# A change to a kernel

A Trainium2 kernel in raw Bass. Each change is traced through the code before it is run; then its result is given, and at the end why.

## The inputs

From the reference program:

~~~python
kernel_name = 'mk_adaln_ffn_d2_seqx_r4_2b4a86'
~~~

The reference program's inputs, by name, type and shape:

~~~text
x: float32 [2, 1024, 256]
fside_16xSxS_0: float32 [16, 1024, 1024]
cond_64: float32 [2, 64]
mask_BxS_bk0: bool [2, 1024]
L0_cond_g_in: float32 [256]
L0_cond_null_attn_bias: float32 [16]
L0_cond_Wq: float32 [256, 1024]
L0_cond_Wkv: float32 [256, 128]
L0_cond_Wo: float32 [1024, 256]
L0_cond_g_out: float32 [256]
L0_ffn_norm_weight: float32 [256]
L0_ffn_router_weight: float32 [16, 256]
L0_ffn_router_bias: float32 [16]
L0_ffn_fc1_weight: float32 [16, 1024, 256]
L0_ffn_fc1_bias: float32 [16, 1024]
L0_ffn_fc2_weight: float32 [16, 256, 1024]
L0_ffn_fc2_bias: float32 [16, 256]
L1_cond_wt: float32 [8, 256]
L1_cond_wg: float32 [8, 64]
L1_cond_w_gate: float32 [8, 256, 128]
L1_cond_w_up: float32 [8, 256, 128]
L1_cond_w_down: float32 [8, 128, 256]
L1_cond_sw_gate: float32 [256, 256]
L1_cond_sw_up: float32 [256, 256]
L1_cond_sw_down: float32 [256, 256]
L1_ffn_w_router: float32 [256, 8]
L1_ffn_w1: float32 [8, 256, 1024]
L1_ffn_b1: float32 [8, 1024]
L1_ffn_w2: float32 [8, 1024, 256]
L1_ffn_b2: float32 [8, 256]
~~~

## The kernel

This version passes the check below. Parts that the changes do not touch are left out, as marked.

~~~python
from contextlib import ExitStack
import concourse.bass as bass
from concourse import mybir
P = 128
F32 = mybir.dt.float32
I32 = mybir.dt.int32
U32 = mybir.dt.uint32
U8 = mybir.dt.uint8
F32R = mybir.dt.float32r
HIGH = -4096
ALU = mybir.AluOpType
ACT = mybir.ActivationFunctionType
AX = mybir.AxisListType.X
ds = bass.ds
B, N, D = 2, 1024, 256
KD = D // P
T = B * N // P
QT = N // P
H, DH = 16, 64
E0, F0 = 16, 1024
# ... lines 21 to 25 left out
ROW = D + E0
# ... lines 27 to 38 left out
def bcast(ap, n):
    return ap.unsqueeze(2).to_broadcast([ap.shape[0], ap.shape[1], n])
def repeat(ap, n):
    return ap.unsqueeze(1).to_broadcast([ap.shape[0], n, ap.shape[1]])
def done(n):
    return n + 1
def moe_kernel(nc, x, bias, cond, condT, mask, g_in, null_bias, wq, wkv, wo, g_out, norm_w, rw, rb,
               w1, b1, w2, b2, wt, wg, wgate, wup, wdown, wr, v1, c1, v2, c2, out, upto="end"):
    with ExitStack() as ctx:
        def sem(name):
            return ctx.enter_context(nc.semaphore(name))
# ... lines 50 to 55 left out
        table = dram("table", (B * N + P, ROW))
# ... lines 57 to 70 left out
        w_in = [sem(f"w_in{u}") for u in range(RING)]
        consts_done = sem("consts_done")
        x_in = sem("x_in")
# ... lines 74 to 76 left out
        def load_expert_at(eng, w1t, w2t, e, u):
            eng.dma_start(w1_sb[:, u], w1t[ds(e, 1)].rearrange("a (k p) f -> p (a k) f", p=P)).then_inc(w_in[u], 16)
            eng.dma_start(w2_sb[:, u], w2t[ds(e, 1)].rearrange("a (c p) d -> p (a c) d", p=P)).then_inc(w_in[u], 16)
# ... lines 80 to 93 left out
        lg_all = sb("lg", [P, T + 1, E0], into=mid)
        LT_all = sb("LT", [E0, B * N + P], into=mid)
        lg, LT = lg_all[:, 0:T], LT_all[:, 0:B * N]
        wq_in, wo_in = sem("wq_in"), sem("wo_in")
# ... lines 98 to 123 left out
        att_in, mask_in, moments, rooted, zeroed, acc0_zero, mask_step, pool_step = [
            sem(n) for n in ("att_in", "mask_in", "moments", "rooted", "zeroed", "acc0_zero", "mask_step", "pool_step")]
        ATT_LOADS = 12
        with nc.Block() as block:
            @block.sync
            def _(sp):
# ... lines 130 to 145 left out
                sp.dma_start(acc0.rearrange("(t p) d -> p t d", p=P), repeat(zrow[:], T)).then_inc(acc0_zero, 16)
            @block.gpsimd
            def _(pool):
# ... lines 149 to 160 left out
                pool.affine_select(out=window[:], in_=window[:], compare_op=ALU.is_ge, fill=HIDE, base=N - P,
                                   pattern=[[-1, 2 * N - P]], channel_multiplier=1).then_inc(pool_step, 1)
            @block.vector
            def _(dve):
                dve.wait_ge(mask_in, 16)
                dve.tensor_reduce(anylive[:], mask8[0:1, :].rearrange("p (b t k) -> p b t k", b=B, k=P),
                                  AX, ALU.max).then_inc(mask_step, 1)
# ... lines 168 to 171 left out
                dve.tensor_reduce(startf[:], anylive[:], AX, ALU.min).then_inc(mask_step, 1)
                dve.wait_ge(mask_step, 3)
                dve.tensor_scalar(start[:], startf[:], float(QT), None, ALU.add).then_inc(mask_step, 1)
                dve.tensor_scalar(hide[:], mask8[:], 1.0, -HIDE, ALU.subtract, ALU.mult).then_inc(mask_step, 1)
                dve.wait_ge(mask_step, 5)
        def live_tiles(eng, name, on_tile, on_keys=None, after=None):
            nq, nk = eng.alloc_register(name + "_nq"), eng.alloc_register(name + "_nk")
            eng.reg_mov(nq, 0)
            eng.reg_mov(nk, 0)
            with eng.Fori(0, B) as b:
                first = eng.value_load(start[0:1, ds(b, 1)], min_val=0, max_val=QT)
                with eng.If(first < QT):
                    with eng.Fori(first, QT) as qt:
                        if on_tile:
                            on_tile(b, qt, eng.snap(nq))
                        if on_keys:
                            with eng.Fori(first, qt + 1) as kt:
                                on_keys(b, qt, kt, eng.snap(nq), eng.snap(nk))
                                eng.reg_add(nk, nk, 1)
                        if after:
                            after(b, qt, eng.snap(nq), eng.snap(nk))
                        eng.reg_add(nq, nq, 1)
            return nq
        with ExitStack() as ph:
# ... lines 196 to 203 left out
            nv2_ready, nv2_turned, nv2_kept, unseen_done = [sem(n) for n in ("nv2_ready", "nv2_turned", "nv2_kept", "unseen_done")]
            stats_done, xn_row, xn_t, xn_col, xn_kept, kv_done, kv_kept = [
                sem(n) for n in ("stats_done", "xn_row", "xn_t", "xn_col", "xn_kept", "kv_done", "kv_kept")]
            with nc.Block() as block:
# ... lines 208 to 213 left out
                def _(pool):
                    def tile(b, qt, n):
                        pool.wait_ge(xn_col, 2 * n + 2)
                        pool.tensor_tensor(held[:, 0:1], ones[:, 0:1], ones[:, 0:1], ALU.mult)
                        pool.tensor_copy(xnT[:, :, ds(b * N + qt * P, P)], xcol[:]).then_inc(xn_kept, 1)
                    live_tiles(pool, "pool_kv", tile)
                @block.vector
                def _(dve):
# ... lines 222 to 227 left out
                    def tile_stats(b, qt, n):
                        t = b * QT + qt
                        dve.bn_stats(stats[:, ds(t, 1)].rearrange("p a s -> p (a s)"),
                                     x_sb[:, ds(t, 1)].rearrange("p a d -> p (a d)")).then_inc(stats_done, 1)
                    tiles = live_tiles(dve, "dve_stats", tile_stats)
                    dve.wait_ge(stats_done, done(dve.snap(tiles)))
# ... lines 234 to 237 left out
                    def tile(b, qt, n):
                        t = b * QT + qt
                        dve.wait_ge(xn_t, done(n))
                        dve.tensor_scalar(xrow[:], x_sb[:, ds(t, 1)].rearrange("p a d -> p (a d)"),
                                          mom[:, MEAN, ds(t, 1)], mom[:, RSTD, ds(t, 1)],
                                          ALU.subtract, ALU.mult).then_inc(xn_row, 1)
# ... lines 244 to 247 left out
                def _(act):
                    act.wait_ge(att_in, 16 * ATT_LOADS)
                    act.activation(nv2[:], repeat(nv[:], 2), ACT.Copy).then_inc(nv2_ready, 1)
                    act.wait_ge(nv2_turned, 1)
                    act.activation(nv2T[:], pn[:, 0:P], ACT.Copy).then_inc(nv2_kept, 1)
                    act.wait_ge(moments, 8)
                    act.activation(mom[:, TMQ], mom[:, TMP], ACT.Sqrt).then_inc(rooted, 1)
                    for half in range(2):
                        rows = slice(half * DH, (half + 1) * DH)
                        act.activation(nk2[rows, half:half + 1], nkT[rows, 0:1], ACT.Copy)
                    def tile(b, qt, n):
                        act.wait_ge(xn_t, done(n + 1))
                        act.wait_ge(xn_kept, done(n))
                        for k in range(KD):
                            act.activation(xcol[:, k], pt[:, k * P:(k + 1) * P], ACT.Copy, scale=gcol[:, k:k + 1]).then_inc(xn_col, 1)
                        act.wait_ge(kv_done, n + 1)
                        act.activation(kT[:, ds(b * N + qt * P, P)], pk[:, 0:P], ACT.Copy).then_inc(kv_kept, 1)
                        act.activation(v_sb[:, ds(b * QT + qt, 1)].rearrange("p a d -> p (a d)"), pv[:, 0:DH],
                                       ACT.Copy).then_inc(kv_kept, 1)
# ... lines 267 to 292 left out
        with ExitStack() as ph:
            bias_sb = sb("bias_sb", [P, 2, H, P], into=ph)
            sc = sb("sc", [P, H, P], into=ph)
# ... lines 296 to 298 left out
            qT = sb("qT", [P, FC, P], into=ph)
            kblk = sb("kblk", [P, P], into=ph)
            vblk = sb("vblk", [P, DH], into=ph)
            comb = sb("comb", [P, P], into=ph)
            st = sb("st", [P, 8, H], into=ph)
            MAX, LEN, TMAX, NEG, DIF, ALPHA, RS, RL = range(8)
            yr = sb("yr", [P, D], into=ph)
            row = sb("row", [P, D], into=ph)
            col = sb("col", [P, KD, P], into=ph)
            st6 = sb("st6", [P, 6], into=ph)
            mv = sb("mv", [P, 8], into=ph)
            lgr = sb("lgr", [P, E0], into=ph)
            pS = ps("pS", [P, 4, 512], ph)
            pT = ps("pT", [P, 2, 512], ph)
# ... lines 313 to 327 stand in the diff
                if len(tile.shape) == 2:
                    return tile.rearrange("p (a i r) -> p a r i", a=2, r=2)[:, g // 2, g % 2]
                return tile.rearrange("p (a i r) k -> p a r i k", a=2, r=2)[:, g // 2, g % 2]
            def heads(g):
                return [8 * (g // 2) + g % 2 + 2 * i for i in range(4)]
            with nc.Block() as block:
                @block.sync
                def _(sp):
                    for s in (bias_in, pv_done, bias_ready, row_out, k_step, k_done):
                        sp.sem_inc(s, 1)
                    sp.sem_inc(ot_done, 2)
                    for s in (o_ready, ot_ready, ot_high):
                        sp.sem_inc(s, 1)
                    sp.sem_inc(sc_ready, 5)
                    def keys(b, qt, kt, nq, nk):
                        sp.wait_ge(bias_in, done(nk * 16))
                        sp.wait_ge(sc_ready, done(nk * 4))
                        sp.dma_start(bias_sb[:, ds(nk % 2, 1)].rearrange("p a h k -> p (a h) k"),
                                     bias[:, ds(qt * P, P), ds(kt * P, P)].rearrange("h q k -> q h k")).then_inc(bias_in, 16)
# ... lines 347 to 350 left out
                def _(pool):
                    def keys(b, qt, kt, nq, nk):
                        pool.wait_ge(pv_done, done(nk * 4))
                        pool.wait_ge(bias_ready, done(nk * 4))
                        pool.tensor_tensor(comb[:], window[:, ds((kt - qt + QT - 1) * P, P)],
                                           hide[:, ds(b * N + kt * P, P)], ALU.add).then_inc(comb_ready, 1)
                        pool.tensor_copy(kblk[:], kT[:, ds(b * N + kt * P, P)]).then_inc(staged, 1)
                        pool.tensor_copy(vblk[:], v_sb[:, ds(b * QT + kt, 1)].rearrange("p a d -> p (a d)")).then_inc(staged, 1)
                        pool.wait_ge(comb_ready, nk + 1)
                        pool.wait_ge(bias_in, done(nk * 16 + 16))
                        for g in range(4):
                            part = by_bank(bias_sb[:, ds(nk % 2, 1)].rearrange("p a h k -> p (a h) k"), g)
                            pool.tensor_tensor(part, part, repeat(comb[:], 4), ALU.add).then_inc(bias_ready, 1)
                    live_tiles(pool, "pool_att", None, keys)
                @block.tensor
                def _(pe):
                    def project(n):
                        pe.wait_ge(o_ready, n + 1)
                        for c in range(FC):
                            ins = pe.transpose(pT[:, c // 4, (c % 4) * P:(c % 4 + 1) * P],
                                               O[:, 2 * c:2 * c + 2].rearrange("p h d -> p (h d)"), ident[:])
                            if c % 4 == 3:
                                ins.then_inc(ot_done, 1)
                        pe.wait_ge(ot_ready, n + 1)
                        pe.wait_ge(ot_high, n + 1)
                        for c in range(FC):
                            ins = pe.matmul(pO[:, 0, 0:D], OT[:, c], wo_sb[:, c], start=(c == 0), stop=(c == FC - 1))
                        ins.then_inc(o_proj, 1)
                    def logits(n):
                        pe.wait_ge(f_step, n * FSTEP + FSTEP)
                        for k in range(KD):
                            ins = pe.transpose(pT[:, 0, k * P:(k + 1) * P], row[:, k * P:(k + 1) * P], ident[:])
                        ins.then_inc(row_turned, 1)
                        pe.wait_ge(col_ready, n + 1)
                        for k in range(KD):
                            ins = pe.matmul(pT[:, 1, 0:E0], col[:, k], rw_sb[:, k], start=(k == 0), stop=(k == KD - 1))
# ... lines 387 to 407 stand in the diff
                            at = (h % 2) * DH
                            ins = pe.matmul(pS[:, 2 * (h // 8) + h % 2, (h % 8 // 2) * P:(h % 8 // 2 + 1) * P],
                                            qT[at:at + DH, h // 2], kblk[at:at + DH, :], start=True, stop=True)
                            if h % 8 >= 6:
                                ins.then_inc(s_done, 1)
# ... lines 413 to 419 stand in the diff
                                ins = pe.transpose(pT[:, g % 2, i * P:(i + 1) * P], sc[:, h], ident[:])
                            ins.then_inc(t_done, 1)
                        def weigh(g):
                            pe.wait_ge(pt_ready, nk * 4 + g + 1)
                            for i, h in enumerate(heads(g)):
                                ins = pe.matmul(pO[:, h // 8, (h % 8) * DH:(h % 8 + 1) * DH], PT[:, g % 2, i], vblk[:],
                                                start=True, stop=True)
                            ins.then_inc(pv_done, 1)
                        turn(0)
                        for g in range(1, 4):
                            turn(g)
# ... lines 431 to 437 stand in the diff
                    act.reg_mov(last, T)
                    def roots(n):
                        for m, at in enumerate((9, 22)):
                            act.wait_ge(f_step, n * FSTEP + at)
                            act.activation(mv[:, 6:7], mv[:, 5:6], ACT.Sqrt).then_inc(f_root, 1)
                    def columns(n):
                        act.wait_ge(row_turned, n + 1)
                        act.activation(col[:].rearrange("p k t -> p (k t)"), pT[:, 0, 0:D], ACT.Copy).then_inc(col_ready, 1)
# ... lines 446 to 468 stand in the diff
                                               accum_out=st[:, RS, h:h + 1]).then_inc(p_ready, 1)
                        def keep(g):
                            act.wait_ge(t_done, nk * 4 + g + 1)
                            if g >= 2:
                                act.wait_ge(pv_done, done(nk * 4 + g - 1))
                            act.activation(PT[:, g % 2].rearrange("p h q -> p (h q)"), pT[:, g % 2], ACT.Copy).then_inc(pt_ready, 1)
                        exps(0)
                        for g in range(1, 4):
                            exps(g)
                            keep(g - 1)
                        act.activation(st[:, ALPHA], st[:, DIF], ACT.Exp).then_inc(alpha_ready, 1)
                        keep(3)
                    def after(b, qt, nq, nk):
                        act.wait_ge(ot_done, nq * 2 + 4)
# ... lines 483 to 491 stand in the diff
                def _(dve):
                    def moments_of(at, rows):
                        dve.bn_stats(st6[:], rows).then_inc(f_step, 1)
                        dve.wait_ge(f_step, at + 1)
                        dve.tensor_tensor(mv[:, 1:2], st6[:, 1:2], st6[:, 4:5], ALU.add).then_inc(f_step, 1)
                        dve.tensor_tensor(mv[:, 2:3], st6[:, 1:2], st6[:, 4:5], ALU.subtract).then_inc(f_step, 1)
                        dve.tensor_tensor(mv[:, 4:5], st6[:, 2:3], st6[:, 5:6], ALU.add).then_inc(f_step, 1)
                        dve.wait_ge(f_step, at + 4)
                        dve.tensor_scalar(mv[:, 0:1], mv[:, 1:2], 0.5, None, ALU.mult).then_inc(f_step, 1)
                        dve.tensor_tensor(mv[:, 3:4], mv[:, 2:3], mv[:, 2:3], ALU.mult).then_inc(f_step, 1)
                        dve.tensor_scalar(mv[:, 5:6], mv[:, 4:5], 1.0 / D, EPS, ALU.mult, ALU.add).then_inc(f_step, 1)
                        dve.wait_ge(f_step, at + 7)
                    last = dve.alloc_register("dve_last")
                    dve.reg_mov(last, T)
                    def turned(n):
                        dve.wait_ge(ot_done, 2 * n + 1)
                        dve.tensor_copy(OT[:, 0:FC // 2].rearrange("p c q -> p (c q)"), pT[:, 0]).then_inc(ot_ready, 1)
                    def norms(n, heads_done, keep):
                        at = n * FSTEP
                        dve.wait_ge(o_proj, heads_done)
                        dve.tensor_copy(yr[:], pO[:, 0, 0:D]).then_inc(f_step, 1)
                        dve.wait_ge(f_step, at + 1)
                        moments_of(at + 1, yr[:])
                        dve.scalar_tensor_tensor(mv[:, 5:6], mv[:, 3:4], 0.25, mv[:, 5:6], ALU.mult, ALU.add).then_inc(f_step, 1)
                        dve.wait_ge(f_root, n * 2 + 1)
                        dve.reciprocal(mv[:, 7:8], mv[:, 6:7]).then_inc(f_step, 1)
                        dve.wait_ge(f_step, at + 10)
                        dve.tensor_scalar(yr[:], yr[:], mv[:, 0:1], mv[:, 7:8], ALU.subtract, ALU.mult).then_inc(f_step, 1)
                        dve.wait_ge(f_step, at + 11)
                        dve.tensor_tensor(yr[:], yr[:], go_b[:], ALU.mult).then_inc(f_step, 1)
                        dve.wait_ge(f_step, at + 12)
                        moments_of(at + 12, yr[:])
                        dve.tensor_tensor(mv[:, 4:5], mv[:, 0:1], mv[:, 0:1], ALU.mult).then_inc(f_step, 1)
                        dve.scalar_tensor_tensor(mv[:, 5:6], mv[:, 3:4], 0.25, mv[:, 5:6], ALU.mult, ALU.add).then_inc(f_step, 1)
                        dve.wait_ge(f_step, at + 21)
                        dve.tensor_tensor(mv[:, 5:6], mv[:, 5:6], mv[:, 4:5], ALU.add).then_inc(f_step, 1)
                        dve.wait_ge(f_root, n * 2 + 2)
                        dve.reciprocal(mv[:, 7:8], mv[:, 6:7]).then_inc(f_step, 1)
                        dve.wait_ge(f_step, at + 23)
                        dve.wait_ge(row_out, done(n * 16))
                        dve.scalar_tensor_tensor(row[:], yr[:], mv[:, 7:8], nw_b[:], ALU.mult, ALU.mult).then_inc(f_step, 1)
                        dve.wait_ge(lg_done, n + 1)
                        dve.tensor_tensor(lgr[:], pT[:, 1, 0:E0], rb_b[:], ALU.add).then_inc(lg_row, 1)
                        dve.wait_ge(lg_row, n + 1)
# ... lines 536 to 547 stand in the diff
                                          ALU.mult).then_inc(lt_kept, 1)
# ... lines 549 to 555 stand in the diff
                        dve.tensor_copy(O[:], repeat(nv[:], H)).then_inc(q_step, 1)
                    def keys(b, qt, kt, nq, nk):
                        at = nk * KSTEP
                        dve.wait_ge(q_step, nq * QSTEP + 3)
                        dve.wait_ge(k_done, done(nk * 2))
                        dve.wait_ge(k_step, done(at))
                        mine = [[by_bank(st[:, n], g) for n in range(8)] for g in range(4)]
                        def put(step, ins):
                            ins.then_inc(k_step, 1)
                        def add(g):
                            dve.wait_ge(bias_ready, done(nk * 4 + g + 1))
                            dve.wait_ge(s_done, nk * 4 + g + 1)
                            dve.tensor_tensor(by_bank(sc[:], g), pS[:, g].rearrange("p (i k) -> p i k", k=P),
                                              by_bank(bias_sb[:, ds(nk % 2, 1)].rearrange("p a h k -> p (a h) k"), g),
                                              ALU.add).then_inc(sc_ready, 1)
                        def largest(g, step):
                            dve.wait_ge(sc_ready, done(nk * 4 + g + 5))
                            put(step, dve.tensor_reduce(mine[g][TMAX], by_bank(sc[:], g), AX, ALU.max))
# ... lines 574 to 585 stand in the diff
                            put(step + 1, dve.tensor_scalar(mine[g][NEG], mine[g][TMAX], -1.0, None, ALU.mult))
                        add(0)
                        largest(0, 1)
                        add(1)
                        joined(0, 2, 1)
                        largest(1, 3)
                        shifts(0, 4, 2)
                        add(2)
                        joined(1, 6, 3)
                        largest(2, 7)
                        shifts(1, 8, 6)
                        add(3)
# ... lines 598 to 616 stand in the diff
                            dve.tensor_tensor(mine, mine, pO[:, half], ALU.add).then_inc(k_done, 1)
                    def after(b, qt, nq, nk):
                        dve.wait_ge(k_done, done(nk * 2))
                        dve.wait_ge(k_step, done(nk * KSTEP))
                        dve.reciprocal(st[:, RL], st[:, LEN]).then_inc(q_step, 1)
# ... lines 622 to 630 stand in the diff
        with ExitStack() as picked:
            b1_sb = sb("b1_sb", [P, E0, FC], into=picked)
            b2_sb = sb("b2_sb", [P, E0, D], into=picked)
            with ExitStack() as ph:
                top = sb("top", [P, 2, T], into=ph)
                chunk = sb("chunk", [P, 2, CW], into=ph)
                best = sb("best", [P, CAP], into=ph)
                pick = sb("pick", [P, CAP], U32, into=ph)
                pickf = sb("pickf", [P, CAP], into=ph)
                lists = sb("lists", [E0, CPE, CAP], into=ph)
                merge = sb("merge", [E0, 2, CPE // 2, CAP], into=ph)
                least = sb("least", [E0, 1], into=ph)
                lowest = sb("lowest", [P, 1], into=ph)
                test = sb("test", [P, 2, CAP], into=ph)
                num = sb("num", [P, 8], into=ph)
                GREATER, EQUAL, LEFT, TAKEN, FIRST, BASE = range(6)
                place = sb("place", [P, 3, CAP], into=ph)
                hot = sb("hot", [P, E0, CAP], into=ph)
# ... lines 649 to 652 left out
                spread = sb("spread", [E0, P], into=ph)
# ... lines 654 to 658 left out
                soft, soft_exp, gates_out, step, e_in, chunk_in, lists_in, pe_step, c_step = [
                    sem(n) for n in ("soft", "soft_exp", "gates_out", "pick_step", "e_in", "chunk_in", "lists_in",
# ... lines 661 to 663 left out
                with nc.Block() as block:
                    @block.sync
                    def _(sp):
                        sp.dma_start(chunk[:, 0], LT[:].rearrange("e (c k) -> e c k", c=CPE)).then_inc(chunk_in, 16)
# ... lines 668 to 670 left out
                        sp.dma_start(table[0:B * N, D:ROW].rearrange("(t p) e -> p t e", p=P), lg[:]).then_inc(gates_out, 16)
                        sp.wait_ge(step, SORTED)
# ... lines 673 to 677 left out
                    def _(pool):
                        pool.memset(spread[:], 0.0).then_inc(c_step, 1)
                        pool.affine_select(out=same[:].rearrange("p (e c) -> p e c", c=CPE), in_=ones[:].rearrange("p (e c) -> p e c", c=CPE),
                                           compare_op=ALU.is_ge, fill=0.0, base=0, pattern=[[-CPE, E0], [0, CPE]],
                                           channel_multiplier=1).then_inc(c_step, 1)
                        pool.wait_ge(c_step, 2)
                        pool.affine_select(out=same[:].rearrange("p (e c) -> p e c", c=CPE), in_=same[:].rearrange("p (e c) -> p e c", c=CPE),
                                           compare_op=ALU.is_ge, fill=0.0, base=CPE - 1, pattern=[[CPE, E0], [0, CPE]],
                                           channel_multiplier=-1).then_inc(c_step, 1)
                        pool.affine_select(out=spread[:].rearrange("p (e c) -> p e c", c=CPE), in_=spread[:].rearrange("p (e c) -> p e c", c=CPE),
                                           compare_op=ALU.not_equal, fill=1.0, base=0, pattern=[[-1, E0], [0, CPE]],
# ... lines 689 to 697 left out
                    def _(dve):
                        dve.tensor_reduce(top[:, 0], lg[:], AX, ALU.max).then_inc(soft, 1)
                        dve.wait_ge(soft, 1)
                        dve.tensor_tensor(lg[:], lg[:], bcast(top[:, 0], E0), ALU.subtract).then_inc(soft, 1)
                        dve.wait_ge(soft_exp, 1)
                        dve.tensor_reduce(top[:, 0], lg[:], AX, ALU.add).then_inc(soft, 1)
# ... lines 704 to 706 left out
                        dve.tensor_tensor(lg[:], lg[:], bcast(top[:, 1], E0), ALU.mult).then_inc(soft, 1)
                        steps = [0]
                        def put(ins):
                            steps[0] += 1
                            ins.then_inc(step, 1)
                        def link(ins):
                            put(ins)
                            dve.wait_ge(step, steps[0])
                        dve.wait_ge(chunk_in, 16)
                        for r in range(CAP // 8):
# ... lines 717 to 719 left out
                            put(dve.max_index(pick[:, now], best[:, now], at))
# ... lines 721 to 723 left out
                        while many > 1:
# ... lines 725 to 729 left out
                            while w and many > 1:
                                view = [merge[:, n, 0:many].rearrange("e j (b r w) -> e (j b) r w", r=2, w=w) for n in (side, 1 - side)]
                                put(dve.tensor_tensor(view[1][:, :, 0], view[0][:, :, 0], view[0][:, :, 1], ALU.max))
# ... lines 733 to 735 left out
                        link(dve.tensor_reduce(least[:], merge[:, 0, 0], AX, ALU.min))
                        table_steps.append(steps[0])
                        put(dve.tensor_copy(pickf[:], pick[:]))
# ... lines 739 to 741 left out
                        put(dve.tensor_scalar(test[:, 0], best[:], lowest[:, 0:1], None, ALU.is_gt))
                        link(dve.tensor_scalar(test[:, 1], best[:], lowest[:, 0:1], None, ALU.is_equal))
                        link(dve.tensor_reduce(num[:, GREATER:EQUAL + 1], test[:], AX, ALU.add))
# ... lines 745 to 749 left out
                        link(dve.tensor_tensor(num[:, LEFT:LEFT + 1], num[:, LEFT:LEFT + 1], pn[:, 3:4], ALU.subtract))
# ... lines 751 to 757 left out
                        link(dve.tensor_scalar(place[:, 0], slots[:], num[:, FIRST:FIRST + 1], None, ALU.subtract))
# ... lines 759 to 763 left out
                        put(dve.tensor_copy(pickT[:], pv[:, P:2 * P]))
# ... lines 765 to 776 left out
                    def _(act):
                        act.wait_ge(soft, 2)
                        act.activation(lg[:], lg[:], ACT.Exp).then_inc(soft_exp, 1)
                    @block.tensor
                    def _(pe):
# ... lines 782 to 784 left out
                        pe.wait_ge(step, least_set)
                        pe.matmul(pn[:, 0:1], spread[:], least[:], start=True, stop=True).then_inc(pe_step, 1)
                        pe.wait_ge(step, counted_at)
                        pe.matmul(pn[:, 2:3], same[:], num[:, GREATER:GREATER + 1], start=True, stop=True)
                        pe.matmul(pn[:, 3:4], earlier[:], num[:, EQUAL:EQUAL + 1], start=True, stop=True).then_inc(pe_step, 1)
                        pe.wait_ge(step, taken_at)
                        pe.matmul(pn[:, 4:5], earlier[:], num[:, TAKEN:TAKEN + 1], start=True, stop=True).then_inc(pe_step, 1)
                        pe.transpose(pv[:, P:2 * P], pickf[:], ident[:])
                        pe.wait_ge(step, placed)
# ... lines 794 to 799 left out
                        for e in range(E0):
                            if e % 4 == 0:
                                pe.wait_ge(step, hot_set - 3 + e // 4)
# ... lines 803 to 807 left out
            def expert_phase(tag, src, width, dst, out_width, gidx, sidx, gates, from_row, b1t, b2t, w1t, w2t,
                             experts, act_fn, counts):
                with ExitStack() as ph:
# ... lines 811 to 820 left out
                    (gathered, turned, xt_ready, fc1_done, gelu_done, fc2_done, y_read, yg_ready, scattered, gi_set,
                     si_set, spare_set) = [sem(f"{tag}_{n}") for n in names]
# ... lines 823 to 843 left out
                    with nc.Block() as block:
# ... lines 845 to 857 left out
                        def _(pool):
                            def gather(j, n):
                                pool.tensor_copy(gi[:], gidx[:, ds(j, 1)] if not isinstance(j, int) else gidx[:, j:j + 1]).then_inc(gi_set, 1)
# ... lines 861 to 870 left out
                            def body(j, e, u):
# ... lines 872 to 878 left out
                                pool.tensor_copy(si[:], sidx[:, ds(j, 1)]).then_inc(si_set, 1)
# ... lines 880 to 911 left out
                        def _(act):
                            def body(j, e, u):
                                act.wait_ge(fc2_done, done(j))
                                for c in range(FC):
                                    if c % 4 == 0:
                                        act.wait_ge(fc1_done, j * 2 + c // 4 + 1)
                                    act.activation(hT[:, c], pH[:, c // 4, (c % 4) * P:(c % 4 + 1) * P], act_fn,
                                                   bias=b1t[:, ds(e, 1), c]).then_inc(gelu_done, 1)
                            per_block(act, "act", body)
                        @block.vector
                        def _(dve):
# ... lines 923 to 932 left out
                            def body(j, e, u):
# ... lines 934 to 937 left out
                                dve.tensor_tensor(yt[:], pY[:, 0:D], b2t[:, ds(e, 1)].rearrange("p a d -> p (a d)"), ALU.add).then_inc(y_read, 1)
# ... lines 939 to 954 left out
        lg = sb("lg2", [P, T, E1], into=late)
# ... lines 956 to 965 left out
        late_const = sem("late_const")
        c_late = sem("c_late")
        acc1_set = sem("acc1_set")
        x_split, x_kept = sem("x_split"), sem("x_kept")
# ... lines 970 to 992 left out
        cw_in = [sem(f"cw_in{u}") for u in range(2)]
# ... lines 994 to 1000 left out
        class Logits:
            def __init__(self, tag, ph, rows, router, banks, cond_bias=None, shared=None):
# ... lines 1003 to 1006 left out
                self.row_ready, self.turned, self.low_ready, self.high_ready, self.lg_done, self.lt_ready, self.back = [
                    sem(tag + n) for n in ("row_ready", "turned", "low_ready", "high_ready", "lg_done", "lt_ready", "back")]
            def pe_logits(self, pe, c):
# ... lines 1010 to 1014 left out
                ins.then_inc(self.lg_done, 1)
# ... lines 1016 to 1044 left out
            def scalar(self, act, between=None):
                def keep(c):
                    act.wait_ge(self.lg_done, c + 1)
# ... lines 1048 to 1051 left out
                for c in range(NCH):
                    act.wait_ge(self.turned, 2 * c + 1)
                    act.activation(x1T[:, 0, c * CH:(c + 1) * CH], self.pt[:, c % 2, 0], ACT.Copy).then_inc(self.low_ready, 1)
# ... lines 1055 to 1062 left out
        with ExitStack() as ph:
# ... lines 1064 to 1073 left out
            y_out = sem("y_out")
            pc = low_banks[:, 3]
            sums_in = [sem(f"f_sums_in{c}") for c in range(NCH)]
            f_in, f_step, cond_done, cond_kept, f_exp = [
                sem(f"f_{n}") for n in ("in", "step", "cond_done", "cond_kept", "exp")]
# ... lines 1079 to 1088 left out
            w_kept, w_split, up_done, ga_ready, lk_ready, hid_ready, hi_ready, lo_ready, down_done, acc_done = [
                sem(f"d_{n}") for n in ("w_kept", "w_split", "up_done", "ga_ready", "lk_ready",
# ... lines 1091 to 1108 left out
            def rest_of_weights(pool, e, u):
                pool.wait_ge(w_kept, e + 1)
                pool.tensor_tensor(cparts[:, u, 1], cw[:, u], cparts[:, u, 0], ALU.subtract).then_inc(w_split, 1)
            def gated_pool(pool):
                def body(e, s, u, c, last):
# ... lines 1114 to 1117 left out
                    pool.tensor_tensor(hidl[:, c % 2], hid[:, c % 2], hidh[:, c % 2], ALU.subtract).then_inc(lo_ready, 1)
# ... lines 1119 to 1152 left out
            def gated_scalar(act):
                def keep(u, e, arrived):
                    act.wait_ge(cw_in[u], arrived)
                    act.activation(cparts[:, u, 0], cw[:, u], ACT.Copy).then_inc(w_kept, 1)
                def body(e, s, u, c, last):
                    act.wait_ge(up_done, s + 1)
                    act.wait_ge(lk_ready, s)
                    act.activation(ga[:], pG[:, c % 2], ACT.Copy).then_inc(ga_ready, 1)
# ... lines 1161 to 1165 left out
                    act.activation(hidh[:, c % 2], hid[:, c % 2], ACT.Copy).then_inc(hi_ready, 1)
                    if isinstance(s, int) and s == 0:
                        act.wait_ge(f_step, 3 * NCH + 3)
                        act.activation(lg[:], lg[:], ACT.Exp, scale=0.5).then_inc(f_exp, 1)
# ... lines 1170 to 1193 left out
            with nc.Block() as block:
                @block.sync
                def _(sp):
# ... lines 1197 to 1210 left out
                    sp.dma_start(acc1[0:B * N, :].rearrange("(t p) d -> p t d", p=P), x_sb[:]).then_inc(acc1_set, 16)
                    sp.wait_ge(late_const, 2)
                    sp.dma_start(acc1[B * N:B * N + WIDE, :].rearrange("(s p) d -> p s d", p=SUB),
                                 repeat(zpad[0:SUB], NSUB)).then_inc(acc1_set, 16)
# ... lines 1215 to 1229 left out
                def _(dve):
                    steps = [0]
                    def link(ins):
                        steps[0] += 1
                        ins.then_inc(f_step, 1)
                        dve.wait_ge(f_step, steps[0])
                    def low_part(c):
                        at = slice(CH * c, CH * c + CH)
                        dve.wait_ge(x_kept, c + 1)
                        dve.tensor_tensor(xparts[:, 1, :, at], x1T[:, :, at], xparts[:, 0, :, at], ALU.subtract).then_inc(x_split, 1)
# ... lines 1240 to 1293 left out
                def _(act):
                    act.wait_ge(cond_done, 1)
                    act.activation(cond_bias[:], pc[0:E1, 0:B], ACT.Copy).then_inc(cond_kept, 1)
                    act.wait_ge(cond_kept, 1)
                    def keep_high(c):
# ... lines 1299 to 1301 left out
                        act.activation(xparts[:, 0, :, at], x1T[:, :, at], ACT.Copy).then_inc(x_kept, 1)
                    act.wait_ge(cw_in[0], 48)
                    act.activation(cparts[:, 0, 0], cw[:, 0], ACT.Copy).then_inc(w_kept, 1)
# ... lines 1305 to 1309 left out
                def _(pe):
                    pe.wait_ge(f_in, 64)
                    pe.matmul(pc[0:E1, 0:B], wg_sb[:], cT[:], start=True, stop=True).then_inc(cond_done, 1)
# ... lines 1313 to 1325 left out
        w_hi, w_lo = sem("w_hi"), sem("w_lo")
        W_ROUND = E0 // RING
        def keep_high(act, e):
            act.wait_ge(w_in[e % RING], 32 * (W_ROUND + 1 + e // RING))
            act.activation(w1h[:, e % 2].rearrange("p k f -> p (k f)"),
                           w1_sb[:, e % RING].rearrange("p k f -> p (k f)"), ACT.Copy).then_inc(w_hi, 1)
            act.activation(w2h[:, e % 2].rearrange("p c d -> p (c d)"),
                           w2_sb[:, e % RING].rearrange("p c d -> p (c d)"), ACT.Copy).then_inc(w_hi, 1)
        def low_first(eng, e, n):
            eng.wait_ge(w_hi, 2 * n + 1)
            eng.tensor_tensor(w1l[:, e % 2].rearrange("p k f -> p (k f)"), w1_sb[:, e % RING].rearrange("p k f -> p (k f)"),
                              w1h[:, e % 2].rearrange("p k f -> p (k f)"), ALU.subtract).then_inc(w_lo, 1)
# ... lines 1338 to 1347 left out
            before = sb("before", [P, P], into=ph)
# ... lines 1349 to 1355 left out
            at = sb("at", [P, 2, T], into=ph)
# ... lines 1357 to 1470 left out
        with ExitStack() as ph:
# ... lines 1472 to 1500 left out
            with nc.Block() as block:
# ... lines 1502 to 1589 left out
                def _(act):
                    def columns(j):
                        act.wait_ge(turned, j + 1)
                        act.activation(xh[:], pX[:, :, 0:WIDE], ACT.Copy).then_inc(xh_ready, 1)
# ... lines 1594 to 1605 left out
                def _(dve):
                    def columns(j):
                        dve.wait_ge(xh_ready, j + 1)
                        dve.tensor_tensor(xl[:], pX[:, :, 0:WIDE], xh[:], ALU.subtract).then_inc(x_ready, 1)
# ... lines 1610 to 1678 left out
~~~

## The check

Each version is built for the chip and then run in the instruction-level simulator with its race detector on. The run must end, and the outputs must be finite and agree with the reference within bounds. A version can fail by a data race, a semaphore race, a deadlock, NaN or inf, wrong values, a read of memory that it has not written, or a refusal by the build. The simulator fills memory that was never written with NaN and refuses most reads of bytes that still belong to an earlier tile.

## Change 1, to the kernel above

~~~diff
--- before.py
+++ after.py
@@ -313,15 +313,13 @@
             pO = ps("pO", [P, 2, 512], ph)
             (q_proj, q_ready, null_done, q_step, bias_in, staged, comb_ready, bias_ready, s_done, sc_ready, k_step, p_ready,
              alpha_ready, t_done, pt_ready, pv_done, k_done, o_ready, ot_done, ot_ready, o_proj, q_done, f_step, f_root,
-             row_turned, col_ready, lg_done, lg_row, lt_done, lt_kept, row_out, ot_high) = [sem("t_" + n) for n in (
+             row_turned, col_ready, lg_done, lg_row, lt_done, lt_kept, row_out, ot_high, dead_kept) = [sem("t_" + n) for n in (
                  "q_proj", "q_ready", "null_done", "q_step", "bias_in", "staged", "comb_ready", "bias_ready", "s_done",
                  "sc_ready", "k_step", "p_ready", "alpha_ready", "t_done", "pt_ready", "pv_done", "k_done", "o_ready",
                  "ot_done", "ot_ready", "o_proj", "q_done", "f_step", "f_root", "row_turned", "col_ready", "lg_done",
-                 "lg_row", "lt_done", "lt_kept", "row_out", "ot_high")]
+                 "lg_row", "lt_done", "lt_kept", "row_out", "ot_high", "dead_kept")]
             QSTEP = 4
-            KSTEP = 22
-            SHIFTED = 2
-            sub_ready = sem("t_sub_ready")
+            KSTEP = 20
             NEGATED = (5, 9, 13, 16)
             FSTEP = 24
             def by_bank(tile, g):
@@ -387,21 +385,19 @@
                         ins.then_inc(lg_done, 1)
                         pe.wait_ge(lg_row, n + 1)
                         pe.transpose(pT[0:E0, 0, 0:P], lgr[:], ident[:]).then_inc(lt_done, 1)
-                    logits(0)
                     pe.wait_ge(wq_in, 16)
                     def queries(b, qt, nq):
-                        pe.wait_ge(q_done, nq + 1)
                         for c in range(FC):
                             for k in range(KD):
                                 ins = pe.matmul(pT[:, c // 4, (c % 4) * P:(c % 4 + 1) * P], wq_sb[:, k, c * P:(c + 1) * P],
                                                 xnT[:, k, ds(b * N + qt * P, P)], start=(k == 0), stop=(k == KD - 1))
                         ins.then_inc(q_proj, 1)
                         pe.wait_ge(q_ready, nq * 2 + 2)
-                        pe.wait_ge(f_step, nq * FSTEP + FSTEP + 1)
+                        pe.wait_ge(f_step, nq * FSTEP + 1)
                         for c in range(FC):
                             ins = pe.matmul(pO[:, 0, 2 * c:2 * c + 2], qT[:, c], nk2[:], start=True, stop=True)
                         ins.then_inc(null_done, 1)
-                        logits(nq + 1)
+                        logits(nq)
                     def keys(b, qt, kt, nq, nk):
                         pe.wait_ge(staged, nk * 2 + 2)
                         for h in range(H):
@@ -413,7 +409,7 @@
                         def turn(g):
                             pe.wait_ge(p_ready, nk * 16 + 4 * g + 4)
                             if g == 0:
-                                pe.wait_ge(q_done, nq + 2)
+                                pe.wait_ge(q_done, nq + 1)
                             if g >= 2:
                                 pe.wait_ge(pt_ready, nk * 4 + g - 1)
                             for i, h in enumerate(heads(g)):
@@ -431,7 +427,7 @@
                             weigh(g - 1)
                         weigh(3)
                     tiles = live_tiles(pe, "pe_att", queries, keys, lambda b, qt, nq, nk: project(nq + 1))
-                    logits(pe.snap(tiles) + 1)
+                    logits(pe.snap(tiles))
                 @block.scalar
                 def _(act):
                     last = act.alloc_register("act_last")
@@ -446,23 +442,26 @@
                     def rows_out(n, to, rows):
                         act.wait_ge(f_step, n * FSTEP + FSTEP)
                         act.dma_start(to, rows).then_inc(row_out, 16)
-                    roots(0)
-                    columns(0)
-                    rows_out(0, table[0:B * N, 0:D].rearrange("(t p) d -> p t d", p=P), repeat(row[:], T))
+                    def dead_tiles(n):
+                        with act.If(n < 1):
+                            rows_out(0, table[0:B * N, 0:D].rearrange("(t p) d -> p t d", p=P), repeat(row[:], T))
+                            act.wait_ge(lt_kept, 1)
+                            act.activation(lg[:], repeat(lg_all[:, T], T), ACT.Copy).then_inc(dead_kept, 1)
+                            act.wait_ge(q_done, 1)
+                            act.activation(LT[:].rearrange("e (t p) -> e t p", p=P), repeat(LT_all[:, B * N:], T),
+                                           ACT.Copy).then_inc(dead_kept, 1)
+                            act.wait_ge(row_out, 17)
                     def queries(b, qt, nq):
-                        roots(nq + 1)
+                        roots(nq)
                         act.wait_ge(q_proj, nq + 1)
                         for g in range(2):
                             act.activation(qT[:, 4 * g:4 * g + 4].rearrange("p c q -> p (c q)"), pT[:, g], ACT.Copy,
                                            scale=DH ** -0.5).then_inc(q_ready, 1)
-                        columns(nq + 1)
-                        rows_out(nq + 1, table[ds(act.snap(last) * P, P), 0:D], row[:])
+                        columns(nq)
+                        dead_tiles(nq)
+                        rows_out(nq, table[ds(act.snap(last) * P, P), 0:D], row[:])
                     def keys(b, qt, kt, nq, nk):
                         def exps(g):
-                            if g >= SHIFTED:
-                                act.wait_ge(sub_ready, nk * 2 + g - 1)
-                                act.activation(by_bank(sc[:], g), by_bank(sc[:], g), ACT.Exp).then_inc(p_ready, 4)
-                                return
                             act.wait_ge(k_step, done(nk * KSTEP + NEGATED[g]))
                             for h in heads(g):
                                 act.activation(sc[:, h], sc[:, h], ACT.Exp, bias=st[:, NEG, h:h + 1],
@@ -483,9 +482,10 @@
                         act.activation(OT[:, FC // 2:FC].rearrange("p c q -> p (c q)"), pT[:, 1], ACT.Copy).then_inc(ot_high, 1)
                         act.reg_mov(last, b * QT + qt)
                     tiles = act.snap(live_tiles(act, "act_att", queries, keys, after))
-                    roots(tiles + 1)
-                    columns(tiles + 1)
-                    rows_out(tiles + 1, table[ds(act.snap(last) * P, P), 0:D], row[:])
+                    roots(tiles)
+                    columns(tiles)
+                    dead_tiles(tiles)
+                    rows_out(tiles, table[ds(act.snap(last) * P, P), 0:D], row[:])
                     act.wait_ge(row_out, done(16 * (tiles + 2)))
                     act.activation(held[:, 0:1], ones[:, 0:1], ACT.Copy)
                 @block.vector
@@ -536,12 +536,6 @@
                         dve.wait_ge(lt_done, n + 1)
                         keep()
                     dve.tensor_copy(pO[:, 0, 0:D], unseen[:]).then_inc(o_proj, 1)
-                    def keep_dead():
-                        dve.tensor_copy(lg[:], repeat(lgr[:], T)).then_inc(lt_kept, 1)
-                        dve.tensor_copy(LT[:].rearrange("e (t p) -> e t p", p=P), repeat(pT[0:E0, 0, 0:P], T)).then_inc(q_done, 1)
-                        dve.wait_ge(lt_kept, 1)
-                        dve.wait_ge(q_done, 1)
-                    norms(0, 1, keep_dead)
                     def keep():
                         tile = dve.snap(last)
                         dve.tensor_scalar(lg_all[:, ds(tile, 1)].rearrange("p a e -> p (a e)"), lgr[:], 1.0, None,
@@ -549,7 +543,7 @@
                         dve.tensor_scalar(LT_all[:, ds(tile * P, P)], pT[0:E0, 0, 0:P], 1.0, None,
                                           ALU.mult).then_inc(q_done, 1)
                     def queries(b, qt, nq):
-                        norms(nq + 1, nq + 1, keep)
+                        norms(nq, nq + 1, keep)
                         dve.wait_ge(null_done, nq + 1)
                         dve.tensor_tensor(st[:, MAX], pO[:, 0, 0:H], nullb[:], ALU.add).then_inc(q_step, 1)
                         dve.memset(st[:, LEN], 1.0).then_inc(q_step, 1)
@@ -574,12 +568,6 @@
                         def joined(g, step, wait):
                             dve.wait_ge(k_step, done(at + wait))
                             put(step, dve.tensor_tensor(mine[g][TMAX], mine[g][TMAX], mine[g][MAX], ALU.max))
-                        def shifted(g):
-                            dve.tensor_tensor(by_bank(sc[:], g), by_bank(sc[:], g), bcast(mine[g][TMAX], P),
-                                              ALU.subtract).then_inc(sub_ready, 1)
-                        def summed(g, step):
-                            dve.wait_ge(p_ready, nk * 16 + 4 * g + 4)
-                            put(step, dve.tensor_reduce(mine[g][RS], by_bank(sc[:], g), AX, ALU.add))
                         def shifts(g, step, wait):
                             dve.wait_ge(k_step, done(at + wait))
                             put(step, dve.tensor_tensor(mine[g][DIF], mine[g][MAX], mine[g][TMAX], ALU.subtract))
@@ -598,19 +586,15 @@
                         joined(2, 10, 7)
                         largest(3, 11)
                         shifts(2, 12, 10)
-                        shifted(2)
                         joined(3, 14, 11)
                         shifts(3, 15, 14)
-                        shifted(3)
                         dve.wait_ge(k_step, done(at + 16))
                         put(17, dve.tensor_copy(st[:, MAX], st[:, TMAX]))
                         dve.wait_ge(alpha_ready, nk + 1)
                         put(18, dve.tensor_tensor(O[:], O[:], bcast(st[:, ALPHA], DH), ALU.mult))
                         put(19, dve.tensor_tensor(st[:, LEN], st[:, LEN], st[:, ALPHA], ALU.mult))
-                        summed(2, 20)
-                        summed(3, 21)
-                        dve.wait_ge(k_step, done(at + 21))
-                        put(22, dve.tensor_tensor(st[:, LEN], st[:, LEN], st[:, RS], ALU.add))
+                        dve.wait_ge(k_step, done(at + 19))
+                        put(20, dve.tensor_tensor(st[:, LEN], st[:, LEN], st[:, RS], ALU.add))
                         for half in range(2):
                             dve.wait_ge(pv_done, done(nk * 4 + 2 * half + 2))
                             mine = O[:, 8 * half:8 * half + 8].rearrange("p h d -> p (h d)")
@@ -622,9 +606,12 @@
                         dve.wait_ge(q_step, nq * QSTEP + 4)
                         dve.tensor_tensor(O[:], O[:], bcast(st[:, RL], DH), ALU.mult).then_inc(o_ready, 1)
                         turned(nq + 1)
+                        dve.wait_ge(dead_kept, 2)
+                        dve.wait_ge(row_out, 17)
                         dve.reg_mov(last, b * QT + qt)
                     tiles = dve.snap(live_tiles(dve, "dve_att", queries, keys, after))
-                    norms(tiles + 1, tiles + 1, keep)
+                    norms(tiles, tiles + 1, keep)
+                    dve.wait_ge(dead_kept, 2)
         if upto == "att":
             return
         att.close()
~~~

### Trace

1. The diff, hunk by hunk.
 - Semaphores: adds `dead_kept`, drops `sub_ready` and `SHIFTED`; `KSTEP` goes from 22 to 20.
 - PE: the leading `logits(0)` goes; `queries` loses `wait_ge(q_done, nq + 1)` and waits `f_step` 24 lower; `logits(nq)`, `turn` and the tail `logits` use indices one lower. Touches pT, pO.
 - ACT: round 0 outside the loop goes; new `dead_tiles(n)` under `act.If(n < 1)` issues a DMA from `row`, and copies `lg_all[:, T]` and `LT_all[:, B*N:]` over `lg` and `LT`. Rounds are renumbered. All four exp groups use bias and `accum_out`.
 - DVE: `keep_dead` and `norms(0, 1, keep_dead)` go; `norms(nq, nq + 1, keep)`; `shifted` and `summed` go; `after` waits `dead_kept` 2 and `row_out` 17; tail `norms(tiles, tiles + 1, keep)`.

2. Does `KSTEP = 20` match the k_step increments? `largest` and `joined` give one step each and `shifts` two, ending with 15 and 16. Then come 17, 18, 19 and 20, which makes 20 per key tile. `NEGATED = (5, 9, 13, 16)` matches `shifts` at 4, 8, 12 and 15. The final LEN add waits for `done(at + 19)`, which covers the multiplication of LEN. Closed.

3. Are RS for groups 2 and 3 ready when step 20 reads them? ACT runs exps 0 to 3, then the ALPHA activation with `alpha_ready`. The Trainium skill describes the ScalarE queue as strict FIFO, and DVE waits `alpha_ready, nk + 1` before step 18. The increments also add up: every exp adds 1 to `p_ready` as its line ends, four per group, 16 per key tile, which is what `turn` waits for. Closed as far as the printed counts go.

4. Can PE overwrite pT without the removed q_done wait? For nq = 0 the earlier block has ended. For nq = 1, the previous tile had at least one key tile, since `Fori(first, qt + 1)` has kt = qt. There `turn(0)` waits `q_done, nq + 1` = 1, so DVE's read of pT in `keep` of norms(0) had ended. `project(1)` then waits for `ot_ready` and `ot_high` after the O transposes. Closed.

5. Is pO safe? norms(0) waits `o_proj` 1, met by the copy of `unseen`. It copies pO to yr as f_step 1. PE writes the null scores after `f_step, nq * FSTEP + 1` = 1. For nq = 1, norms(1) waits `o_proj` 2 from project(1), and PE waits 25, the first step of norms(1). Closed.

6. Does round 0 deadlock? ACT does roots(0), the qT copies, columns(0), then `dead_tiles`. PE has `col_ready` 1, sets `lg_done` and waits `lg_row` 1. DVE gives `lg_row`, PE gives `lt_done`, DVE's `keep` gives `lt_kept` 1 and `q_done` 1. ACT's two waits in `dead_tiles` are then met. `row_out` starts at 1 by `sp.sem_inc(s, 1)` and the dead DMA takes it to 17, so that wait ends. No cycle.

7. Do the dead copies collide with `keep` of later tiles? `keep` of round 0 writes slot T, because DVE's `last` is T. ACT reads that slot after `lt_kept` 1 and `q_done` 1. DVE's `after` waits `dead_kept` 2 before `last` moves to a live tile, so norms(1) writes lg and LT later. With no live tile, the tail wait covers it. The table rows are covered too: ACT waits `row_out` 17 before it issues a further row DMA. Closed.

8. Who reads `row`, and when may DVE write it again? In norms: `dve.wait_ge(row_out, done(n * 16))`, then `dve.scalar_tensor_tensor(row[:], yr[:], ...)`. The diff does not alter that wait. The DMAs that read `row` in the new order are:
 - round 0, inside `dead_tiles`: the broadcast to the whole table, row_out 1 to 17;
 - round 0, after it: `rows_out(nq, table[ds(act.snap(last) * P, P), 0:D], row[:])` with last = T, row_out 17 to 33;
 - round 1: 33 to 49, and so on.

9. First trips. norms(0) waits 1 and writes row; right. norms(1) waits 16 + 1 = 17. The dead DMA alone meets 17, and ACT has even waited for it before issuing the second one. The second DMA also reads row[:], and its completion is 33. norms(1) needs 33 and asks for 17. In the old numbering, norms(1) followed just one DMA, so 17 was complete; the renumbering lowered n by one but left the same number of DMAs.

10. Does another wait order that second DMA before DVE's write? Its only completion signal is `row_out`. Waits on it are ACT's 17, DVE's 17 in `after`, the norms waits, and the last `done(16 * (tiles + 2))` on ACT at the end of the block. DVE depends on ACT through `f_root`, `ot_high` and others, but these show at most that ACT issued the DMA. The Trainium skill (DMA page) names the completion semaphore, at its full increment, as what tells that data has landed; issue does not. So DVE's write of `row` in norms(1) and the pad-row DMA's read of `row` are unordered.

11. Middle and last trips. norms(2) waits 33, with three DMAs issued, ending at 49. In general n + 1 DMAs precede norms(n) and the wait covers n. Round 1's DMA can be issued while round 0's pad DMA is in flight, so 33 at norms(2) may also be reached by a mixture of their increments, a semaphore ambiguity that follows later. The tail total is 1 + 16 (tiles + 2), so the final wait on ACT is right.

12. Is norms(1) reached at all? Any live tile gives it, from the next tile or from the tail `norms(tiles, ...)`. Only a fully dead mask would avoid it. The mask's drawing is not printed, but a mask with no live tile would leave attention idle.

13. Weighing. The counts, PSUM reuse and the dead copies close. The one-short `row_out` wait does not: it leaves the write of `row` unordered with a DMA read at norms(1), on every schedule with a live tile. The semaphore ambiguity at norms(2) comes after it. In simulated time the DMA would probably be long finished, so values need not go wrong, but a detector that follows ordering should report the pair. The forecast is a data race on `row`.

Verdict before the run: it fails with a data race (chance of passing: 6 in 100).

### Result

The version failed with a data race.

~~~text
RaceCondition: Single-core race (core 0)
WRITE(row) without proper synchronization with prior op READ(row) that updates t_row_out to 33, but this WRITE only waited on t_row_out >= 17. The prior op is SDMA packets on HWDGE queue of Activation (qActDynamicHW) engines 0,1,2,3,4,5,6,7,8,9,10,11,12,13,14,15 (#1 on engine 0).
Prior Instruction I-1022 : ACT DMACopy out=[dt.float32@table_set:R[Activation_tmp_1020][[272, 128], [1, 256]], R64[Activation_bcreg1_lo:Activation_bcreg1_hi]] in=[dt.float32@row_set:[[256, 128], [1, 256]], R64[Activation_bcreg1_lo:Activation_bcreg1_hi]] queue=qActDynamicHW mode=Copy oob_is_err=True cce_op=AluOpType.bypass single_packet=False ant_dge_precooked=True  update:S[t_row_out]+=16
Current Instruction I-1267 : DVE TensorScalarPtr wait:S[t_row_out]>=R[DVE_tmp_1264] out=[dt.float32@row_set:[[256, 128], [1, 256]]] in=[dt.float32@yr_set:[[256, 128], [1, 256]], dt.float32@mv_set+7:[[8, 128], [1, 1]], dt.float32@nw_b_set:[[256, 128], [1, 256]]] op0=AluOpType.mult reverse0=False op1=AluOpType.mult reverse1=False apply_transpose=False is_tensor_scalar_addr=False is_scalar_tensor_tensor=True is_tensor_tensor_scan=False negate_second_output=False  update:S[t_f_step]++1
~~~

## Why change 1 failed

Another version passed the same check. Against the failing version:

~~~diff
--- before.py
+++ after.py
@@ -313,11 +313,11 @@
             pO = ps("pO", [P, 2, 512], ph)
             (q_proj, q_ready, null_done, q_step, bias_in, staged, comb_ready, bias_ready, s_done, sc_ready, k_step, p_ready,
              alpha_ready, t_done, pt_ready, pv_done, k_done, o_ready, ot_done, ot_ready, o_proj, q_done, f_step, f_root,
-             row_turned, col_ready, lg_done, lg_row, lt_done, lt_kept, row_out, ot_high, dead_kept) = [sem("t_" + n) for n in (
+             row_turned, col_ready, lg_done, lg_row, lt_done, lt_kept, row_out, ot_high, dead_kept, dead_rows) = [sem("t_" + n) for n in (
                  "q_proj", "q_ready", "null_done", "q_step", "bias_in", "staged", "comb_ready", "bias_ready", "s_done",
                  "sc_ready", "k_step", "p_ready", "alpha_ready", "t_done", "pt_ready", "pv_done", "k_done", "o_ready",
                  "ot_done", "ot_ready", "o_proj", "q_done", "f_step", "f_root", "row_turned", "col_ready", "lg_done",
-                 "lg_row", "lt_done", "lt_kept", "row_out", "ot_high", "dead_kept")]
+                 "lg_row", "lt_done", "lt_kept", "row_out", "ot_high", "dead_kept", "dead_rows")]
             QSTEP = 4
             KSTEP = 20
             NEGATED = (5, 9, 13, 16)
@@ -444,13 +444,14 @@
                         act.dma_start(to, rows).then_inc(row_out, 16)
                     def dead_tiles(n):
                         with act.If(n < 1):
-                            rows_out(0, table[0:B * N, 0:D].rearrange("(t p) d -> p t d", p=P), repeat(row[:], T))
+                            act.wait_ge(f_step, FSTEP)
+                            act.dma_start(table[0:B * N, 0:D].rearrange("(t p) d -> p t d", p=P),
+                                          repeat(row[:], T)).then_inc(dead_rows, 16)
                             act.wait_ge(lt_kept, 1)
                             act.activation(lg[:], repeat(lg_all[:, T], T), ACT.Copy).then_inc(dead_kept, 1)
                             act.wait_ge(q_done, 1)
                             act.activation(LT[:].rearrange("e (t p) -> e t p", p=P), repeat(LT_all[:, B * N:], T),
                                            ACT.Copy).then_inc(dead_kept, 1)
-                            act.wait_ge(row_out, 17)
                     def queries(b, qt, nq):
                         roots(nq)
                         act.wait_ge(q_proj, nq + 1)
@@ -486,7 +487,8 @@
                     columns(tiles)
                     dead_tiles(tiles)
                     rows_out(tiles, table[ds(act.snap(last) * P, P), 0:D], row[:])
-                    act.wait_ge(row_out, done(16 * (tiles + 2)))
+                    act.wait_ge(dead_rows, 16)
+                    act.wait_ge(row_out, done(16 * (tiles + 1)))
                     act.activation(held[:, 0:1], ones[:, 0:1], ACT.Copy)
                 @block.vector
                 def _(dve):
@@ -607,7 +609,7 @@
                         dve.tensor_tensor(O[:], O[:], bcast(st[:, RL], DH), ALU.mult).then_inc(o_ready, 1)
                         turned(nq + 1)
                         dve.wait_ge(dead_kept, 2)
-                        dve.wait_ge(row_out, 17)
+                        dve.wait_ge(dead_rows, 16)
                         dve.reg_mov(last, b * QT + qt)
                     tiles = dve.snap(live_tiles(dve, "dve_att", queries, keys, after))
                     norms(tiles, tiles + 1, keep)
~~~

`dead_tiles(0)` sends one DMA from `row` on `row_out` (1 to 17) and ACT waits for it. `rows_out(0, ...)` then sends a second one from the same `row` (17 to 33). DVE's norms(1) writes `row` after `dve.wait_ge(row_out, done(n * 16))`, which is 17 for n = 1, so it covers only the dead DMA. The message names that pair: the ACT DMA that updates to 33 and the DVE write that waited for 17.

The wait line also stands in the passing kernel. There the dead DMA belonged to round 0 and the pad-row DMA to round 1, so n rounds meant n DMAs. The change put two DMAs into the new round 0.

The repair moves the dead DMA to `dead_rows`. Then `row_out` counts one DMA per round: norms(1) waits 17 for round 0, norms(2) waits 33 for round 1. The dead read of `row` is covered by `dve.wait_ge(dead_rows, 16)` in `after`, before norms(1). That is a cure.

The deciding rule comes from the message and the Trainium skill's DMA page: data is known to have landed only at the completion semaphore's full increment. By that page a chip is exposed too; corrupted rows there are not run, and the long attention work between makes them a matter of timing.

The trace in hindsight. The forecast was right. Steps 8 to 10 decided it: DMAs at 17 and 33, a wait of 17, and no other wait on the second completion; the message confirms both numbers and the pair.

Step 11 is false in one place: "In general n + 1 DMAs precede norms(n)". None precedes norms(0); it holds from norms(1) on.

The ambiguity of step 11 at norms(2) was not reported, since the race came first. The passing version lacks it: round 1's DMA follows norms(1), whose wait of 17 is now round 0's full completion.

The pass agrees with the closures of steps 2 to 7 as far as the simulator sees. Step 12 rested on a mask whose drawing is not printed; the reported race shows that norms(1) was in the program reached.

To carry over. When rounds of a loop are renumbered or a one-off DMA is folded into round 0, recount how many DMAs on the shared semaphore have read the buffer before each later write, and compare that total with the wait's formula for the first rounds.
